# A change to a kernel

A Trainium2 kernel in raw Bass. Each change is traced through the code before it is run; then its result is given, and at the end why.

## The inputs

From the reference program:

~~~python
kernel_name = 'mk_conv_preact_d4_conv_nchw16_r4_534e66'
~~~

The reference program's inputs, by name, type and shape:

~~~text
x: float32 [8, 16, 32, 32]
L0_conv_W: float32 [4, 4, 48, 48, 3, 3]
L0_conv_b: float32 [4, 4, 48]
L1_conv_K: float32 [3, 3, 16, 16]
L3_conv_W: float32 [4, 4, 48, 48, 3, 3]
L3_conv_b: float32 [4, 4, 48]
~~~

## The kernel

This version passes the check below. Parts that the changes do not touch are left out, as marked.

~~~python
from contextlib import ExitStack
import numpy as np
import concourse.bass as bass
from concourse import mybir
F32 = mybir.dt.float32
F16 = mybir.dt.float16
ALU = mybir.AluOpType
ACT = mybir.ActivationFunctionType
AX = mybir.AxisListType
COLS, ROWS = 4, 4
N_GRID = COLS * ROWS
C = 16
RIGHT, UP, DOWN = range(3)
IMAGES, SIDE = 8, 32
HALVES = 2
NI = IMAGES // HALVES
PAIRS = SIDE // 2
PITCH = SIDE + 2
STORED = PAIRS + 1
PIX = PAIRS * SIDE
Q = 2 * C
TAPS = 6
NINE = 9
W_SCALE = 256.0
GN_EPS = 1e-05
BANKS = 8
# ... lines 27 to 31 left out
NOT_PACKED = [(3, 1), (3, 2)]
# ... lines 33 to 36 left out
BUSY_N = 256
# ... lines 38 to 54 left out
def scheme(c, r):
    plain = (c, r) in NOT_PACKED
# ... lines 57 to 72 left out
WEIGHTS = {
# ... lines 74 to 92 left out
CONV = (-1, -1)
SETS = [("L0", c, r) for c, r in ORDER] + [("L1",) + CONV] + [("L3", c, r) for c, r in ORDER]
# ... lines 95 to 104 left out
def scheme_of(s):
    return IN_PLACE if s[0] == "L1" else scheme(*s[1:])
def jobs_in(c, r):
    if c <= 0:
        return [(0, 4, 1, k) for k in range(NI if c == 0 else 1)]
    return [(first, count, tiles, k) for first, count, tiles in PARTS[len(streams_out(c, r))] for k in range(NI // tiles)]
def images_in(c, r, k):
    if c == 0:
        return [k]
    _, _, tiles, n = jobs_in(c, r)[k]
    return [t * (NI // tiles) + n for t in range(tiles)]
def lanes_of(c, r, stream, b):
# ... lines 117 to 119 left out
    if c == 0:
        return [(t, 1, Q * ((t + item_of(r, stream)) % 4), t) for t in range(NI)]
    slot = 0
    for first, count, tiles in PARTS[len(outs)]:
        each = NI // tiles
        if first <= outs.index(stream) < first + count:
            return [(t * each, each, 128 // tiles * t + Q * (outs.index(stream) - first), slot) for t in range(tiles)]
# ... lines 127 to 130 left out
    return sorted(streams_out(0, r), reverse=True)
def size_of(s):
    return {IN_PLACE: "first", THREE_PACKED: "heavy"}.get(scheme_of(s), "light")
def program_order():
    def grid(first):
# ... lines 136 to 142 stand in the diff
    if st[0] != "cell":
        return 1
    return 0 if joint(SETS[st[1]]) and st[2] == 1 else len(jobs_in(*SETS[st[1]][1:]))
def build(nc, x, weights, biases, consts, out):
    with ExitStack() as ctx:
        def sb(name, shape, dt):
            return ctx.enter_context(nc.sbuf_tensor(name, shape, dt))
        def sem(name):
            return ctx.enter_context(nc.semaphore(name))
        res = sb("res", [128, HALVES, PIX], F32)
        inp = [[sb(f"inp{b}{r}", [128, NI, 2, STORED, PITCH], F16) for r in range(ROWS)] for b in range(HALVES)]
        cell_rows = [[sb(f"cell_out{b}{k}", [128, 1 + NI * 2 * STORED, PITCH], F16) for k in range(2)] for b in range(HALVES)]
        cell_out = [[t[:, 1:].rearrange("p (i e a) x -> p i e a x", i=NI, e=2) for t in ts] for ts in cell_rows]
        normed_rows = [sb(f"normed16_{b}", [128, 1 + 2 * STORED, PITCH], F16) for b in range(HALVES)]
        normed16 = [t[:, 1:].rearrange("p (e a) x -> p e a x", e=2) for t in normed_rows]
        normed = sb("normed", [128, HALVES, PIX], F32)
        zeros = sb("zeros", [128, BUSY_N], F16)
        warm = sb("warm", [128, 1], F32)
        act_out = sb("act_out", [128, T_RING, PIX], F32)
        raw = sb("raw", [128, RAW_RING, RAW_WIDTH], F32)
        w16 = {size: [sb(f"w16_{size}{n}", [128, SIZES[size]], F16) for n in range(SLOTS[size])] for size in SIZES}
# ... lines 164 to 187 stand in the diff
        raw_high = sem("raw_high")
        weights_ready = sem("weights_ready")
        zeroed = sem("zeroed")
        pads_zeroed = sem("pads_zeroed")
        zeros_ready = sem("zeros_ready")
        sums_ready = sem("sums_ready")
        act_bank_read = sem("act_bank_read")
        dve_bank_read = [sem(f"dve_bank_read{b}") for b in range(HALVES)]
        high_done = sem("high_done")
        cell_written = sem("cell_written")
        dve_step = sem("dve_step")
# ... lines 199 to 204 stand in the diff
        high_split = sem("high_split")
        normed_ready = sem("normed_ready")
        low_split = sem("low_split")
        stored = sem("stored")
        shifts_moved = [sem(f"shifts_moved{b}") for b in range(HALVES)]
        packed_early = sem("packed_early")
        packed = sem("packed")
        dve_shift_done = sem("dve_shift_done")
        act_shift_done = sem("act_shift_done")
        dve_moved = sem("dve_moved")
        act_moved = sem("act_moved")
        pool_moved = {(b, r): sem(f"pool_moved{b}_{r}") for b in range(HALVES) for r in range(ROWS)}
        moved = {(b, r, s): sem(f"moved{b}_{r}_{s}") for b in range(HALVES) for r in range(ROWS) for s in range(3)}
# ... lines 218 to 226 stand in the diff
        feeds = {0: 0, 1: N_GRID, 3: N_GRID + 1}
        entries = [(feeds[n], b) for n in feeds for b in range(HALVES)]
        halves = {b: [st for st in program if st[0] == "cell" and st[2] == b] for b in range(HALVES)}
        def arrival(b, r, s):
            return pool_moved[b, r] if s == RIGHT else moved[b, r, s]
        def moves(st, queue="sp"):
            _, i, h = st
            _, c, r = SETS[i]
            source = cell_out[h][cell_no[st] % 2].rearrange("p i e a x -> p i e (a x)")
            found = []
            for s in sorted(streams_out(c, r), key=[DOWN, UP, RIGHT].index):
                tc, tr = target(c, r, s)
                if not jobs[st] or tc == COLS or tc == 0 or (queue == "pool") != (s == RIGHT) or s in copied(c, r):
                    continue
                quad = places(tc, tr, s)[0][1]
                for b in range(HALVES) if joint(SETS[i]) else [h]:
                    goal = inp[b][tr].rearrange("p i e a x -> p i e (a x)")
                    for image, each, lane, slot in lanes_of(c, r, s, b):
                        for par in range(2):
                            p = lane + C * par
                            d = Q * quad + C * par
                            length = 2 * each * STORED * PITCH - par * PITCH
                            give, take = (v.rearrange("p i e x -> p (i e x)") for v in
                                          (source[p:p + C, slot:slot + each], goal[d:d + C, image:image + each]))
# ... lines 251 to 253 left out
        def copies(st, engine):
            _, i, b = st
            _, c, r = SETS[i]
            source = cell_out[b][cell_no[st] % 2]
# ... lines 258 to 273 left out
        for st in packing:
            n, (_, c, r) = cells.index(st), SETS[st[1]]
            def newest(streams):
                sources = [{RIGHT: (c - 1, r), UP: (c - 1, r + 1), DOWN: (c, r - 1)}[s] for s in streams]
# ... lines 278 to 299 left out
        for n, st in enumerate(late):
# ... lines 301 to 309 left out
        for st in cells:
            _, i, b = st
            _, c, r = SETS[i]
            if (c, r) != (0, 0):
                for s in streams_in(c, r) if c else []:
# ... lines 315 to 321 left out
                    else:
                        signal = arrival(b, r, s)
                        arrivals[st, s].append((signal, totals[signal.name]))
            for s in streams_out(c, r):
                tc, tr = target(c, r, s)
                for signal in [arrival(h, tr, s) for h in range(HALVES)] if tc < COLS else []:
# ... lines 328 to 331 left out
                    left.setdefault(st, []).append((signal, totals[signal.name]))
            if st in copied_before:
                left.setdefault(st, []).extend((done, copied_before[st] + 1) for _, done in copiers.values())
        high_no = {}
        for st in cells:
            if SETS[st[1]][1:] not in HIGH_ON_ACT + [(COLS - 1, ROWS - 1)]:
                for j in jobs[st]:
                    high_no[j] = len(high_no) + 1
        def written(st):
            return emptied[jobs[st][-1]][1]
        splits = [0, 1] + [i for at in AFTER for i in AFTER[at]]
        split_no = {i: n + 1 for n, i in enumerate(splits)}
        home, user, slot_of = {}, {}, {}
        for i in splits:
            size = size_of(SETS[i])
            n = len([o for o in home if size_of(SETS[o]) == size])
            home[i] = w16[size][n % SLOTS[size]]
# ... lines 349 to 352 left out
        def _(sp):
            def load_weights(p):
                i = splits[p]
                rows, blocks, _ = WEIGHTS[scheme_of(SETS[i])]
                width = blocks * width_of(SETS[i])
                if p >= RAW_RING:
                    sp.wait_ge(weights_ready, p - RAW_RING + 1)
                sp.dma_start(raw[0:rows, p % RAW_RING, 0:width], weights[i, 0:rows, 0:width]).then_inc(
                    raw_loaded[p % RAW_RING], 16)
# ... lines 362 to 367 stand in the diff
                load_weights(p)
            ahead = RAW_RING
            for at, st in enumerate(cells):
                while at and ahead < len(splits) and split_no[splits[ahead - RAW_RING]] <= 2 + len(
                        [i for o in cells[:at] for i in AFTER.get(o[1:], [])]):
# ... lines 373 to 375 left out
                for k, signal, source, to in moves(st):
                    if k > bank_no:
                        sp.wait_ge(cell_written, emptied[jobs[st][k]][1])
                    bank_no = k
                    sp.dma_start(to, source).then_inc(signal, 16)
                if bank_no < len(jobs[st]) - 1:
                    sp.wait_ge(cell_written, written(st))
            for b in range(HALVES):
                sp.dma_start(out[b], res[:, b, :]).then_inc(stored, 16)
# ... lines 385 to 392 stand in the diff
            last.then_inc(zeroed, 1)
            for k in range(2):
                for b in range(HALVES):
                    pool.memset(cell_rows[b][k][:, :, 0:PITCH:PITCH - 1], 0.0)
                    last = pool.memset(cell_rows[b][k][:, 0:1 + NI * 2 * STORED:STORED, 1:1 + SIDE], 0.0)
            last.then_inc(zeroed, 1)
            def move_shifts(st):
                _, i, b = st
                r = SETS[i][2]
                for signal, count in arrivals[st, RIGHT]:
                    pool.wait_ge(signal, count)
                source = inp[b][r][0:Q, :, 0].rearrange("p i a x -> p i (a x)")
                for dx in range(3):
                    to = shifts[b, r][Q * dx:Q * dx + Q].rearrange("p i a x -> p i (a x)")
                    n = STORED * PITCH - dx
                    pool.dma_start(to[:, :, 0:n], source[:, :, dx:dx + n]).then_inc(shifts_moved[b], 16)
            for st in cells:
# ... lines 410 to 412 left out
                for k, signal, source, to in moves(st, "pool"):
                    if k > last_k:
                        pool.wait_ge(cell_written, emptied[jobs[st][k]][1])
                    last_k = k
                    pool.dma_start(to, source).then_inc(signal, 16)
        @block.tensor
        def _(pe):
            def conv(st, k):
                _, i, b = st
                n_out = set_shape(SETS[i])[1]
                first, count, tiles, _ = jobs_in(*SETS[i][1:])[k]
                m = count * Q
                r = SETS[i][2]
                steps = products(scheme_of(SETS[i]))
                j = jobs[st][k]
                for n, (rows, plane, off, dx, block_no) in enumerate(steps):
                    if k == 0 and n == 0 and scheme_of(SETS[i]) == TWO_PACKED:
                        pe.wait_ge(packed, pack_no[st] - 1)
                    if k == 0 and st in pack_no and plane == 1 and steps[n - 1][1] != 1:
                        pe.wait_ge(packed, pack_no[st])
                    for t, image in enumerate(images_in(*SETS[i][1:], k)):
                        p, w = 128 // tiles * t, (block_no * n_out + first) * Q
                        source = shifts[b, r][0:rows, image] if plane == 2 else inp[b][r][0:rows, image, plane]
                        last = pe.matmul(bank[j % BANKS][p:p + m, :],
                                         home[i][0:rows, w:w + m],
                                         source[:, off:off + PAIRS, dx:dx + SIDE],
# ... lines 439 to 444 stand in the diff
                entered = (i, b) in entries
                both = joint(SETS[i])
# ... lines 447 to 457 stand in the diff
                        keep_busy(jobs[st][0], ENTRY_BUSY.get(i, 0) if b == 0 else 0)
                    pe.wait_ge(raw_high, split_no[i])
                for n, (_, plane, off, dx, block_no) in list(enumerate(steps))[begin:end]:
                    if n == NINE:
                        pe.wait_ge(weights_ready, split_no[i])
                    for t, lanes in enumerate(tiles):
                        if entered:
# ... lines 465 to 467 left out
                            if t == 0 and plane == 1 and steps[n - 1][1] == 0:
                                pe.wait_ge(low_split, entries.index((i, b)) + 1)
                            sources = [normed_rows[b]]
                        else:
                            rows = 1 + (2 * t + plane) * STORED
                            for o in above:
                                if n == 0:
                                    pe.wait_ge(high_done, high_no[jobs[o][t]])
                                if plane == 1 and steps[n - 1][1] == 0:
                                    pe.wait_ge(cell_written, emptied[jobs[o][t]][1])
# ... lines 478 to 490 stand in the diff
            def statistic(st, data):
                _, n, b = st
                j = jobs[st][0]
                if j >= BANKS:
                    pe.wait_ge(*emptied[j - BANKS])
                pe.wait_ge(stat_ready[b], 2 * n + (1 if st[0] == "mean" else 2))
                pe.matmul(bank[j % BANKS][:, 0:1], deviator if st[0] == "mean" else averager, data, start=True, stop=True).then_inc(sums_ready, 1)
            def group_mean(n, b):
                statistic(("mean", n, b), own[:, b, 0:1])
            def group_var(n, b):
                statistic(("var", n, b), share[:, b:b + 1])
# ... lines 502 to 507 stand in the diff
                j = jobs[st][0]
                pe.wait_ge(*emptied[j - BANKS])
                keep_busy(j, n)
            def grid_cell(st):
                _, i, b = st
                if scheme_of(SETS[i]) == IN_PLACE:
                    if jobs[st]:
                        conv_in_place(st)
                    return
                for k, j in enumerate(jobs[st]):
                    pe.wait_ge(*emptied[j - BANKS])
                    if k == 0:
# ... lines 520 to 522 left out
                        for s in streams_in(*SETS[i][1:]):
                            for signal, count in arrivals[st, s]:
                                pe.wait_ge(signal, count)
                        if st in early_no:
                            pe.wait_ge(packed_early, early_no[st])
                        if st in shift_no:
                            pe.wait_ge(shifts_moved[b], shift_no[st])
# ... lines 530 to 538 stand in the diff
            conv_in_place(cells[0], 14)
            group_var(0, 1)
            conv_in_place(cells[0])
            for st in cells[1:2 * N_GRID - 1]:
                grid_cell(st)
            conv0, conv1 = [("conv", N_GRID, b) for b in range(HALVES)]
            root0, root1 = cells[2 * N_GRID:2 * N_GRID + 2]
            busy_before(("mean", 1, 0), 10)
# ... lines 547 to 558 stand in the diff
            group_var(2, 0)
            conv_in_place(conv1, 21)
            partner_sums(("gates", 2, 0))
            conv_in_place(conv1)
            busy_before(("mean", 3, 0), 18)
            group_mean(3, 0)
            busy_before(("var", 3, 0), 4)
            group_var(3, 0)
            busy_before(("mean", 2, 1), 4)
            group_mean(2, 1)
            busy_before(("var", 2, 1), 4)
            group_var(2, 1)
            conv_in_place(root0, 12)
            partner_sums(("gates", 2, 1))
            conv_in_place(root0)
            busy_before(("mean", 3, 1), 6)
            group_mean(3, 1)
            busy_before(("var", 3, 1), 4)
            group_var(3, 1)
            busy_before(root1, 8)
            for st in cells[2 * N_GRID + 1:]:
                grid_cell(st)
        def copier(eng, copy, name):
            shift_done, done = copiers[name]
            def shift(st, k):
                if st in copied_before:
                    eng.wait_ge(cell_written, emptied[jobs[st][k]][1])
                    for (to, source), _ in copies(st, name):
                        last = copy(to, source)
                    last.then_inc(shift_done, 1)
            def even_rows(st, k):
                if st in copied_before:
                    eng.wait_ge(shift_done, copied_before[st] + 1)
                    for _, (to, source) in copies(st, name):
                        last = copy(to, source)
                    last.then_inc(done, 1)
            return shift, even_rows
        @block.scalar
        def _(act):
            shift, even_rows = copier(act, act.copy, "act")
            def weights_high(i):
                rows, blocks, _ = WEIGHTS[scheme_of(SETS[i])]
# ... lines 601 to 603 left out
                if user[i] is not None:
                    kind = "conv" if SETS[user[i]][0] == "L1" else "cell"
                    act.wait_ge(sums_ready, (jobs[kind, user[i], HALVES - 1] or jobs[kind, user[i], 0])[-1] + 1)
                act.activation(home[i][0:rows, 0:width], raw[0:rows, p % RAW_RING, 0:width], ACT.Copy,
                               scale=W_SCALE).then_inc(raw_high, 1)
            def zero_pads(b, r):
                pad = zeros[:, 0:2 * PITCH].rearrange("p (e x) -> p e x", e=2).unsqueeze(1).broadcast_to([128, NI, 2, PITCH])
                for plane in range(2):
                    last = act.copy(inp[b][r][:, :, plane, 0:STORED:PAIRS, :], pad)
                if (b, r) in shifts:
                    last = act.copy(shifts[b, r][:, :, 0:STORED:PAIRS, :], pad[0:3 * Q])
                return last
# ... lines 616 to 629 stand in the diff
            def evacuate(st):
                _, i, b = st
                _, c, r = SETS[i]
                col = 4 * ((0 if i < N_GRID else N_GRID) + c * ROWS + r)
                part = [k if c == 0 else int(first > 0) for k, (first, _, _, _) in enumerate(jobs_in(c, r))]
                high_too = (c, r) in HIGH_ON_ACT
                if high_too:
                    for signal, count in left.get(halves[b][cell_no[st] - 2], []):
                        act.wait_ge(signal, count)
                for k, j in enumerate(jobs[st]):
                    act.wait_ge(sums_ready, j + 1)
                    if high_too:
                        act.activation(cell_out[b][cell_no[st] % 2][:, k, 0, 0:PAIRS, 1:1 + SIDE],
                                       bank[j % BANKS][:, :].rearrange("p (a x) -> p a x", a=PAIRS), ACT.Relu,
                                       bias=bias[:, col + part[k]:col + part[k] + 1], scale=1.0 / W_SCALE)
                    n = emptied[j][1] - 1
                    if n >= T_RING:
                        act.wait_ge(cell_written, n - T_RING + 1)
                    act.activation(act_out[:, n % T_RING, :], bank[j % BANKS][:, :], ACT.Relu,
                                   bias=bias[:, col + part[k]:col + part[k] + 1], scale=1.0 / W_SCALE).then_inc(act_bank_read, 1)
                shift(st, k)
                even_rows(st, k)
            def grid_cell(st):
                if jobs[st]:
# ... lines 654 to 660 stand in the diff
            act.wait_ge(zeros_ready, 1)
# ... lines 662 to 669 stand in the diff
                last = zero_pads(1, r)
            last.then_inc(pads_zeroed, 1)
            square_root(0, 1)
            weights_high(1)
            act.wait_ge(biases_loaded, 16)
            for st in cells[:2 * N_GRID - 1]:
                grid_cell(st)
            square_root(1, 0)
            high_part(1, 0)
            grid_cell(cells[2 * N_GRID - 1])
# ... lines 680 to 688 stand in the diff
            high_part(3, 1)
            for i in AFTER[cells[2 * N_GRID][1:]]:
                weights_high(i)
            for st in cells[2 * N_GRID + 1:]:
                grid_cell(st)
        @block.vector
        def _(dve):
            done = [0]
            def step(ins):
                done[0] += 1
                ins.then_inc(dve_step, 1)
                dve.wait_ge(dve_step, done[0])
            def weights_low(i):
                _, blocks, lows = WEIGHTS[scheme_of(SETS[i])]
                m = width_of(SETS[i])
                size = SIZES[size_of(SETS[i])]
                f, w = (v.rearrange("p (k m) -> p k m", m=m) for v in (raw[:, (split_no[i] - 1) % RAW_RING, 0:blocks * m],
                                                                       home[i][:, 0:size // m * m]))
                dve.wait_ge(raw_high, split_no[i])
                for lanes, loaded, to in lows:
                    last = dve.scalar_tensor_tensor(w[lanes, to], f[lanes, loaded], W_SCALE, w[lanes, loaded],
                                                    ALU.mult, ALU.subtract)
                last.then_inc(weights_ready, 1)
# ... lines 712 to 718 stand in the diff
            def group_var(n, b):
                j = jobs["mean", n, b][0]
                own_column = slice(b, b + 1)
                dve.wait_ge(sums_ready, j + 1)
                dve.scalar_tensor_tensor(share[:, own_column], bank[j % BANKS][:, 0:1], bank[j % BANKS][:, 0:1],
                                         own[:, b, 1:2], ALU.mult, ALU.add).then_inc(stat_ready[b], 1)
                dve.tensor_tensor(mean[:, own_column], own[:, b, 0:1], bank[j % BANKS][:, 0:1],
                                  ALU.subtract).then_inc(dve_bank_read[b], 1)
                dve.wait_ge(dve_bank_read[b], emptied[j][1])
            def group_scale(n, b):
                j = jobs["var", n, b][0]
                column = slice(b, b + 1)
                dve.wait_ge(root_ready[b], n + 1)
                step(dve.reciprocal(inverse[:, column], root[:, column]))
                dve.wait_ge(spread_ready[b], n + 1)
                dve.scalar_tensor_tensor(ratio[:, column], inverse[:, column], inverse[:, column],
                                         spread[:, column], ALU.mult, ALU.mult).then_inc(dve_bank_read[b], 1)
                dve.wait_ge(dve_bank_read[b], emptied[j][1])
                step(dve.scalar_tensor_tensor(scale[:, column], ratio[:, column], 0.75, inverse[:, column],
                                              ALU.add, ALU.mult))
            def group_centre(b):
                column = slice(b, b + 1)
                dve.scalar_tensor_tensor(centre[:, column], mean[:, column], -1.0, scale[:, column],
                                         ALU.mult, ALU.mult).then_inc(centre_ready[b], 1)
            def low_part(n, b):
                e = entries.index((feeds[n], b)) + 1
                t = normed[:, b, :].rearrange("p (a x) -> p a x", a=PAIRS)
                dve.wait_ge(high_split, e)
# ... lines 747 to 754 stand in the diff
                t = normed[:, b, :].rearrange("p (a x) -> p a x", a=PAIRS)
                high = normed16[b][:, 0, 0:PAIRS, 1:1 + SIDE]
                dve.wait_ge(zeroed, 1)
                dve.tensor_copy(high, t).then_inc(high_split, 1)
# ... lines 759 to 776 stand in the diff
                                  ALU.subtract, ALU.mult).then_inc(rowsum_ready[b], 1)
# ... lines 778 to 784 stand in the diff
                dve.wait_ge(sums_ready, j + 1)
                total = bank[j % BANKS][:, 0:SIDE].unsqueeze(1).broadcast_to([128, PAIRS, SIDE])
                dve.tensor_tensor(pr, t, total, ALU.mult).then_inc(dve_bank_read[b], 1)
                dve.wait_ge(dve_bank_read[b], emptied[j][1])
# ... lines 789 to 795 stand in the diff
                    r = SETS[i][2]
                    to = inp[b][r]
                    ins = streams_in(*SETS[i][1:])
                    waits = ins[1:2] if which == "early" else ins[-1:] if len(ins) == 3 else ins
                    for s in waits:
                        for signal, count in arrivals[st, s]:
                            dve.wait_ge(signal, count)
# ... lines 803 to 806 left out
                    else:
                        for plane in planes:
                            dve.tensor_copy(to[2 * Q:4 * Q, :, plane, 0:PAIRS],
                                            to[0:2 * Q, :, plane, 1:STORED]).then_inc(packed, 1)
            def cell(st):
                _, i, b = st
                last_cell = SETS[i][1:] == (COLS - 1, ROWS - 1)
                n = cell_no[st]
                if not jobs[st]:
# ... lines 816 to 818 left out
                if n >= 2:
                    for signal, count in left.get(halves[b][n - 2], []):
                        dve.wait_ge(signal, count)
# ... lines 822 to 824 left out
                for k, j in enumerate(jobs[st]):
# ... lines 826 to 829 left out
                    dve.wait_ge(act_bank_read, m + 1)
                    if last_cell:
                        dve.tensor_tensor(res[:, b, :], res[:, b, :], t, ALU.add).then_inc(cell_written, 1)
# ... lines 833 to 853 left out
            def grid_cell(st):
                cell(st)
                for i in AFTER.get(st[1:], []):
                    weights_low(i)
            stats(0, 0)
            group_mean(0, 0)
            group_var(0, 0)
            stats(0, 1)
# ... lines 862 to 868 left out
            for st in cells[:2 * N_GRID - 1]:
                grid_cell(st)
            stats(1, 0)
            group_mean(1, 0)
            pack(cells[2 * N_GRID - 2], 0, [0])
            group_var(1, 0)
            pack(cells[2 * N_GRID - 2], 0, [1])
            group_scale(1, 0)
            group_centre(0)
            step(normalise(0))
            low_part(1, 0)
            grid_cell(cells[2 * N_GRID - 1])
            stats(1, 1)
            group_mean(1, 1)
            group_var(1, 1)
# ... lines 884 to 890 stand in the diff
            group_var(2, 0)
            row_sums(0)
            group_scale(2, 0)
            token_sums(0)
# ... lines 895 to 903 stand in the diff
            group_var(2, 1)
            row_sums(1)
            group_scale(2, 1)
            token_sums(1, meanwhile=0)
            gates(1)
            stats(3, 1)
# ... lines 910 to 913 left out
            step(normalise(1))
            low_part(3, 1)
            for st in cells[2 * N_GRID:]:
                grid_cell(st)
    return nc
def to_lanes(x):
    v = x.reshape(HALVES, NI, C, PAIRS, 2, SIDE).transpose(0, 1, 4, 2, 3, 5)
    return np.ascontiguousarray(v.reshape(HALVES, 128, PIX))
def from_lanes(v):
    v = v.reshape(HALVES, NI, 2, C, PAIRS, SIDE).transpose(0, 1, 3, 4, 2, 5)
    return np.ascontiguousarray(v.reshape(IMAGES, C, SIDE, SIDE))
def in_place_set(w, outs, slots=NI):
    v = np.zeros((NI, 2, C, 3, 3, slots, 2, C), w.dtype)
    for t in range(NI):
        for n, o in enumerate(outs):
            part = w[o * C:o * C + C]
# ... lines 930 to 936 left out
def weight_set(w, outs, how):
    n_in = w.shape[1] // C
    v = np.zeros((n_in, 2, C, 3, 2, len(outs), 2, C), w.dtype)
    for g, o in enumerate(outs):
        part = w[o * C:o * C + C].reshape(C, n_in, C, 3, 3)
# ... lines 942 to 954 left out
        return np.concatenate([a, b, c], axis=1)
# ... lines 956 to 959 left out
def kernel(x, L0_conv_W, L0_conv_b, L1_conv_K, L3_conv_W, L3_conv_b):
    import concourse.bacc as bacc
    from concourse.bass_utils import run_bass_kernel_spmd
    x, k1 = np.asarray(x), np.asarray(L1_conv_K)
    grids = {"L0": (np.asarray(L0_conv_W), np.asarray(L0_conv_b)), "L3": (np.asarray(L3_conv_W), np.asarray(L3_conv_b))}
    weights = np.zeros((len(SETS), 128, RAW_WIDTH), np.float32)
    biases = np.zeros((128, 8 * N_GRID), np.float32)
    for i, (layer, c, r) in enumerate(SETS):
        n_in, n_out = set_shape(SETS[i])
        if layer == "L1":
            w = k1.reshape(C, 3, 3, C).transpose(3, 0, 1, 2)
            outs = [0]
        else:
            outs = streams_out(c, r)
            w = grids[layer][0][c, r][:, :n_in * C]
            lanes = np.stack([grids[layer][1][c, r].reshape(3, C)[o] for o in outs])
            at = 4 * ((0 if layer == "L0" else N_GRID) + c * ROWS + r)
            if c == 0:
                outs = items(r)
                lanes = np.stack([grids[layer][1][c, r].reshape(3, C)[o] for o in outs] + [np.zeros(C, np.float32)] * (4 - n_out))
                for t in range(NI):
                    turned = np.concatenate([lanes[0:2]] * 2) if joint(SETS[i]) else np.roll(lanes, t, axis=0)
                    biases[:, at + t] = np.repeat(turned[:, None], 2, axis=1).reshape(-1)
            for n, (first, count, tiles) in enumerate(PARTS[n_out] if c else []):
                biases[:, at + n] = np.tile(np.repeat(lanes[first:first + count, None], 2, axis=1).reshape(-1), tiles)
        how = scheme_of(SETS[i])
        v = in_place_set(w, outs, width_of(SETS[i]) // Q) if how == IN_PLACE else weight_set(w, outs, how)
        weights[i, :v.shape[0], :v.shape[1]] = v
    lane = np.arange(128)
    image, parity, channel = lane // Q, lane // C % 2, lane % C
# ... lines 990 to 1000 stand in the diff
    out = nc.dram_tensor("x_out", (HALVES, 128, PIX), F32, kind="ExternalOutput").ap()
    build(nc, *args, out)
    result = run_bass_kernel_spmd(nc, [arrays], core_ids=[0])
    return from_lanes(result.results[0]["x_out"])
~~~

## The check

Each version is built for the chip and then run in the instruction-level simulator with its race detector on. The run must end, and the outputs must be finite and agree with the reference within bounds. A version can fail by a data race, a semaphore race, a deadlock, NaN or inf, wrong values, a read of memory that it has not written, or a refusal by the build. The simulator fills memory that was never written with NaN and refuses most reads of bytes that still belong to an earlier tile.

## Change 1, to the kernel above

~~~diff
--- before.py
+++ after.py
@@ -136,7 +136,7 @@
         return [("cell", first + ORDER.index((c, r)), b) for c, r, b in GRID]
     entry = [("mean", 0, 0), ("var", 0, 0), ("mean", 0, 1), ("var", 0, 1)]
     middle = [("mean", 1, 0), ("var", 1, 0), ("cell", N_GRID - 1, 1), ("mean", 1, 1), ("var", 1, 1), ("conv", N_GRID, 0),
-              ("mean", 2, 0), ("var", 2, 0), ("gates", 2, 0), ("conv", N_GRID, 1), ("mean", 3, 0), ("var", 3, 0),
+              ("conv", N_GRID, 1), ("mean", 2, 0), ("var", 2, 0), ("gates", 2, 0), ("mean", 3, 0), ("var", 3, 0),
               ("mean", 2, 1), ("var", 2, 1), ("gates", 2, 1), ("cell", N_GRID + 1, 0), ("mean", 3, 1), ("var", 3, 1)]
     return entry + grid(0)[:-1] + middle + grid(N_GRID + 1)[1:]
 def jobs_of(st):
@@ -164,24 +164,27 @@
         shifts = {(b, r): sb(f"shifts{b}{r}", [3 * Q, NI, STORED, PITCH], F16)
                   for b in range(HALVES) for r in range(1, ROWS - 1)}
         bias = sb("bias", [128, 8 * COLS * ROWS], F32)
-        const = sb("const", [128, 385], F32)
-        averager, partner, row_mask = const[:, 0:128], const[:, 128:256], const[:, 256:257]
-        deviator = const[:, 257:385]
+        const = sb("const", [128, 513], F32)
+        deviator, row_mask, averager, partner = const[:, 0:128], const[:, 128:129], const[:, 129:257], const[:, 257:385]
+        residual_diag = const[:, 385:513]
         stat6 = sb("stat6", [128, HALVES, 6], F32)
         own = sb("own", [128, HALVES, 2], F32)
         mean, share, spread, ratio, root, inverse, scale = (
             sb(name, [128, HALVES], F32) for name in
             ("mean", "share", "spread", "ratio", "root", "inverse", "scale"))
         centre = sb("centre", [128, HALVES], F32)
-        eps4 = sb("eps4", [128, 1], F32)
-        eps16 = sb("eps16", [128, 1], F32)
+        eps4 = sb("eps4", [128, 2], F32)
+        eps16 = sb("eps16", [128, 2], F32)
         rowsum = sb("rowsum", [128, HALVES, SIDE], F32)
         tokens = sb("tokens", [128, HALVES, SIDE], F32)
         mean16 = sb("mean16", [128, HALVES], F32)
         prod = sb("prod", [128, HALVES, PIX], F32)
+        summed = sb("summed", [128, HALVES, PIX], F32)
         gate = sb("gate", [128, HALVES, PAIRS], F32)
         bank = [ctx.enter_context(nc.psum_tensor(f"bank{i}", [128, PIX], F32)) for i in range(BANKS)]
         x_loaded = [sem(f"x_loaded{b}") for b in range(HALVES)]
+        deviator_loaded = sem("deviator_loaded")
+        averager_loaded = sem("averager_loaded")
         consts_loaded = sem("consts_loaded")
         biases_loaded = sem("biases_loaded")
         raw_loaded = [sem(f"raw_loaded{i}") for i in range(RAW_RING)]
@@ -199,6 +202,8 @@
         stat_ready = [sem(f"stat_ready{b}") for b in range(HALVES)]
         centre_ready = [sem(f"centre_ready{b}") for b in range(HALVES)]
         root_ready = [sem(f"root_ready{b}") for b in range(HALVES)]
+        rows_summed = [sem(f"rows_summed{b}") for b in range(HALVES)]
+        summed_ready = [sem(f"summed_ready{b}") for b in range(HALVES)]
         spread_ready = [sem(f"spread_ready{b}") for b in range(HALVES)]
         rowsum_ready = [sem(f"rowsum_ready{b}") for b in range(HALVES)]
         stats_done = [sem(f"stats_done{b}") for b in range(HALVES)]
@@ -218,9 +223,9 @@
         program = program_order()
         order = [(st, k) for st in program for k in range(jobs_of(st))]
         jobs = {st: [j for j, (o, _) in enumerate(order) if o == st] for st in program}
-        emptied, counts = {}, {signal.name: 0 for signal in (act_bank_read, *dve_bank_read)}
+        emptied, counts = {}, {signal.name: 0 for signal in (act_bank_read, *dve_bank_read, *summed_ready)}
         for st in program:
-            signal = act_bank_read if st[0] == "cell" else dve_bank_read[st[2]]
+            signal = act_bank_read if st[0] == "cell" else (summed_ready if st[0] == "conv" else dve_bank_read)[st[2]]
             for j in jobs[st]:
                 counts[signal.name] += 1
                 emptied[j] = (signal, counts[signal.name])
@@ -362,6 +367,7 @@
             sp.dma_start(res[:, 0, :], x[0]).then_inc(x_loaded[0], 16)
             sp.dma_start(res[:, 1, :], x[1]).then_inc(x_loaded[1], 16)
             sp.dma_start(bias[:, :], biases).then_inc(biases_loaded, 16)
+            sp.dma_start(const[:, 257:513], consts[:, 257:513]).then_inc(consts_loaded, 16)
             for b in range(HALVES):
                 sp.wait_ge(x_loaded[b], 16)
             for p in range(1, RAW_RING):
@@ -385,8 +391,10 @@
             sp.wait_ge(stored, 16 * HALVES)
         @block.gpsimd
         def _(pool):
-            pool.memset(eps4[:, :], 0.25 * GN_EPS)
-            pool.memset(eps16[:, :], -0.0625 * GN_EPS)
+            pool.memset(eps4[:, 0:1], 0.25 * GN_EPS)
+            pool.memset(eps4[:, 1:2], 0.25 * GN_EPS * W_SCALE ** 2)
+            pool.memset(eps16[:, 0:1], -0.0625 * GN_EPS)
+            pool.memset(eps16[:, 1:2], -0.0625 * GN_EPS * W_SCALE ** 2)
             pool.memset(zeros[:, :], 0.0).then_inc(zeros_ready, 1)
             for b in range(HALVES):
                 last = pool.memset(normed_rows[b][:, :, :], 0.0)
@@ -439,6 +447,8 @@
                                          start=n == 0, stop=n == len(steps) - 1)
                 last.then_inc(sums_ready, 1)
             emitted = {}
+            def free_bank(j):
+                pe.wait_ge(*emptied[j - BANKS])
             def conv_in_place(st, end=3 * NINE):
                 _, i, b = st
                 r = SETS[i][2]
@@ -447,11 +457,12 @@
                 above = [next(o for o in halves[h] if SETS[o[1]] == (SETS[i][0], 0, r - 1))
                          for h in (range(HALVES) if both else [b])] if not entered else []
                 steps = products(IN_PLACE)
-                tiles = [slice(0, 128)] if SETS[i] == ("L1",) + CONV else [slice(Q * t, Q * t + Q) for t in range(NI)]
+                plain = SETS[i] == ("L1",) + CONV
+                tiles = [slice(0, 128)] if plain else [slice(Q * t, Q * t + Q) for t in range(NI)]
                 begin = emitted.get(st, 0)
                 emitted[st] = end
                 if begin == 0:
-                    for j in jobs[st]:
+                    for j in [] if plain else jobs[st]:
                         if j >= BANKS:
                             pe.wait_ge(*emptied[j - BANKS])
                     if st[0] == "cell" and entered:
@@ -478,13 +489,35 @@
                             sources = [cell_rows[o[2]][cell_no[o] % 2] for o in above]
                         first = rows + off - 1
                         m = 2 * Q if both else 4 * Q
-                        for part, source in enumerate(sources):
-                            last = pe.matmul(bank[jobs[st][t] % BANKS][m * part:m * part + m, :],
-                                             home[i][lanes, block_no * m:block_no * m + m],
-                                             source[lanes, first:first + PAIRS, dx:dx + SIDE],
-                                             start=n == 0, stop=n == len(steps) - 1)
+                        if plain:
+                            y = bank[jobs[st][0] % BANKS][:, :].rearrange("p (a x) -> p a x", a=PAIRS)
+                            w = block_no * m
+                            source = normed_rows[b]
+                            pe.matmul(y[:, 0:PAIRS - 1, 0:SIDE - 1], home[i][:, w:w + m],
+                                      source[:, first:first + PAIRS - 1, dx:dx + SIDE - 1], start=False, stop=False)
+                            for p in range(0, m, Q):
+                                last = pe.matmul(y[p:p + C, PAIRS - 1, 0:SIDE - 1], home[i][:, w + p:w + p + C],
+                                                 source[:, first + PAIRS - 1, dx:dx + SIDE - 1],
+                                                 start=False, stop=False)
+                            if n == len(steps) - 1:
+                                last = pe.matmul(bank[jobs[st][0] % BANKS][:, :].rearrange("p (a x) -> p a x", x=BUSY_N), zeros[:, 0:m],
+                                                 zeros[:, :].unsqueeze(1).broadcast_to([128, PIX // BUSY_N, BUSY_N]),
+                                                 start=False, stop=True)
+                        else:
+                            for part, source in enumerate(sources):
+                                last = pe.matmul(bank[jobs[st][t] % BANKS][m * part:m * part + m, :],
+                                                 home[i][lanes, block_no * m:block_no * m + m],
+                                                 source[lanes, first:first + PAIRS, dx:dx + SIDE],
+                                                 start=n == 0, stop=n == len(steps) - 1)
                         if n == len(steps) - 1:
                             last.then_inc(sums_ready, 1)
+            def residual(st):
+                _, i, b = st
+                j = jobs[st][0]
+                free_bank(j)
+                pe.wait_ge(consts_loaded, 16)
+                pe.wait_ge(stats_done[b], 2)
+                pe.matmul(bank[j % BANKS][:, :], residual_diag, res[:, b, :], start=True, stop=False)
             def keep_busy(j, n):
                 for _ in range(n):
                     pe.matmul(bank[j % BANKS][:, 0:BUSY_N], zeros[:, 0:128], zeros[:, :], start=True, stop=True)
@@ -502,6 +535,7 @@
             def partner_sums(st):
                 j, b = jobs[st][0], st[2]
                 pe.wait_ge(*emptied[j - BANKS])
+                pe.wait_ge(consts_loaded, 16)
                 pe.wait_ge(rowsum_ready[b], 1)
                 pe.matmul(bank[j % BANKS][:, 0:SIDE], partner, tokens[:, b, :], start=True, stop=True).then_inc(sums_ready, 1)
             def busy_before(st, n):
@@ -530,9 +564,10 @@
                     conv(st, k)
             pe.wait_ge(zeros_ready, 1)
             keep_busy(BANKS - 1, 16)
-            pe.wait_ge(consts_loaded, 16)
+            pe.wait_ge(deviator_loaded, 16)
             group_mean(0, 0)
             keep_busy(BANKS - 1, 2)
+            pe.wait_ge(averager_loaded, 16)
             group_var(0, 0)
             keep_busy(BANKS - 1, 2)
             group_mean(0, 1)
@@ -547,12 +582,14 @@
             group_mean(1, 0)
             busy_before(("var", 1, 0), 3)
             group_var(1, 0)
+            residual(conv0)
             grid_cell(cells[2 * N_GRID - 1])
             conv_in_place(conv0, 12)
             group_mean(1, 1)
             conv_in_place(conv0, 15)
             group_var(1, 1)
             conv_in_place(conv0)
+            residual(conv1)
             conv_in_place(conv1, 9)
             group_mean(2, 0)
             conv_in_place(conv1, 12)
@@ -616,14 +653,18 @@
             def square_root(n, b):
                 j = jobs["var", n, b][0]
                 act.wait_ge(sums_ready, j + 1)
-                act.activation(root[:, b:b + 1], bank[j % BANKS][:, 0:1], ACT.Sqrt, bias=eps4[:, 0:1],
+                act.activation(root[:, b:b + 1], bank[j % BANKS][:, 0:1], ACT.Sqrt, bias=eps4[:, n == 2:1 + (n == 2)],
                                scale=0.25).then_inc(root_ready[b], 1)
-                act.activation(spread[:, b:b + 1], bank[j % BANKS][:, 0:1], ACT.Identity, bias=eps16[:, 0:1],
+                act.activation(spread[:, b:b + 1], bank[j % BANKS][:, 0:1], ACT.Identity, bias=eps16[:, n == 2:1 + (n == 2)],
                                scale=-0.0625).then_inc(spread_ready[b], 1)
             def high_part(n, b):
                 act.wait_ge(centre_ready[b], 1 if n == 1 else 2)
                 act.activation(normed16[b][:, 0, 0:PAIRS, 1:1 + SIDE], res[:, b, :].rearrange("p (a x) -> p a x", a=PAIRS),
                                ACT.Identity, bias=centre[:, b:b + 1], scale=scale[:, b:b + 1]).then_inc(high_split, 1)
+            def copy_sums(st):
+                _, _, b = st
+                act.wait_ge(rows_summed[b], 1)
+                act.activation(summed[:, b, :], bank[jobs[st][0] % BANKS][:, :], ACT.Identity).then_inc(summed_ready[b], 1)
             def full_part(b):
                 act.activation(normed[:, b, :], res[:, b, :], ACT.Identity, bias=centre[:, b:b + 1],
                                scale=scale[:, b:b + 1]).then_inc(normed_ready, 1)
@@ -654,7 +695,8 @@
                     evacuate(st)
                 for i in AFTER.get(st[1:], []):
                     weights_high(i)
-            act.dma_start(const[:, :], consts).then_inc(consts_loaded, 16)
+            act.dma_start(const[:, 0:129], consts[:, 0:129]).then_inc(deviator_loaded, 16)
+            act.dma_start(const[:, 129:257], consts[:, 129:257]).then_inc(averager_loaded, 16)
             rows, blocks, _ = WEIGHTS[scheme_of(SETS[0])]
             act.dma_start(raw[0:rows, 0, 0:blocks * width_of(SETS[0])],
                           weights[0, 0:rows, 0:blocks * width_of(SETS[0])]).then_inc(raw_loaded[0], 16)
@@ -662,8 +704,8 @@
             act.activation(warm[:, :], zeros[:, 0:1], ACT.Sqrt)
             for r in range(2):
                 zero_pads(0, r)
+            square_root(0, 0)
             weights_high(0)
-            square_root(0, 0)
             for r in range(2, ROWS):
                 zero_pads(0, r)
             for r in range(ROWS):
@@ -680,9 +722,11 @@
             square_root(1, 1)
             high_part(1, 1)
             square_root(2, 0)
+            copy_sums(("conv", N_GRID, 0))
             square_root(3, 0)
             high_part(3, 0)
             square_root(2, 1)
+            copy_sums(("conv", N_GRID, 1))
             full_part(0)
             evacuate(cells[2 * N_GRID])
             square_root(3, 1)
@@ -712,7 +756,12 @@
             def stats(n, b):
                 if n == 0:
                     dve.wait_ge(x_loaded[b], 16)
-                dve.bn_stats(stat6[:, b, :], res[:, b, :]).then_inc(stats_done[b], 1)
+                source = res[:, b, :]
+                if n == 2:
+                    j = jobs["conv", N_GRID, b][0]
+                    dve.wait_ge(sums_ready, j + 1)
+                    source = bank[j % BANKS][:, :]
+                dve.bn_stats(stat6[:, b, :], source).then_inc(stats_done[b], 1)
             def group_mean(n, b):
                 dve.wait_ge(stats_done[b], n + 1)
                 dve.bn_aggr(own[:, b, :], stat6[:, b, :]).then_inc(stat_ready[b], 1)
@@ -747,8 +796,8 @@
                 dve.tensor_tensor(normed16[b][:, 1, 0:PAIRS, 1:1 + SIDE], t, normed16[b][:, 0, 0:PAIRS, 1:1 + SIDE],
                                   ALU.subtract).then_inc(low_split, 1)
                 dve.wait_ge(low_split, e)
-            def normalise(b):
-                return dve.tensor_scalar(normed[:, b, :], res[:, b, :], mean[:, b:b + 1], scale[:, b:b + 1],
+            def normalise(b, source=res):
+                return dve.tensor_scalar(normed[:, b, :], source[:, b, :], mean[:, b:b + 1], scale[:, b:b + 1],
                                          ALU.subtract, ALU.mult)
             def enter(n, b, meanwhile=None):
                 step(normalise(b))
@@ -759,18 +808,9 @@
                 if meanwhile is not None:
                     weights_low(meanwhile)
                 low_part(n, b)
-            def conv_add(st):
-                b, j = st[2], jobs[st][0]
-                y = bank[j % BANKS][:, :].rearrange("p (a x) -> p a x", a=PAIRS)
-                r = res[:, b, :].rearrange("p (a x) -> p a x", a=PAIRS)
-                dve.wait_ge(sums_ready, j + 1)
-                step(dve.scalar_tensor_tensor(r[:, 0:PAIRS - 1, 0:SIDE - 1], y[:, 0:PAIRS - 1, 0:SIDE - 1],
-                                              1.0 / W_SCALE, r[:, 0:PAIRS - 1, 0:SIDE - 1], ALU.mult, ALU.add))
-                dve.scalar_tensor_tensor(r[:, PAIRS - 1, 0:SIDE - 1], y[:, PAIRS - 1, 0:SIDE - 1], row_mask,
-                                         r[:, PAIRS - 1, 0:SIDE - 1], ALU.mult, ALU.add).then_inc(dve_bank_read[b], 1)
-                dve.wait_ge(dve_bank_read[b], emptied[j][1])
             def row_sums(b):
-                dve.tensor_reduce(rowsum[:, b, :], res[:, b, :].rearrange("p (a x) -> p x a", a=PAIRS), AX.X, ALU.add)
+                y = bank[jobs["conv", N_GRID, b][0] % BANKS][:, :].rearrange("p (a x) -> p x a", a=PAIRS)
+                dve.tensor_reduce(rowsum[:, b, :], y, AX.X, ALU.add).then_inc(rows_summed[b], 1)
                 step(dve.tensor_scalar(mean16[:, b:b + 1], mean[:, b:b + 1], float(PAIRS), None, ALU.mult))
             def token_sums(b, meanwhile=None):
                 dve.tensor_scalar(tokens[:, b, :], rowsum[:, b, :], mean16[:, b:b + 1], scale[:, b:b + 1],
@@ -778,7 +818,8 @@
                 if meanwhile is not None:
                     dve.wait_ge(normed_ready, 1)
                     low_part(3, meanwhile)
-                step(normalise(b))
+                dve.wait_ge(summed_ready[b], 1)
+                step(normalise(b, summed))
             def gates(b):
                 j = jobs["gates", 2, b][0]
                 t, pr = (v[:, b, :].rearrange("p (a x) -> p a x", a=PAIRS) for v in (normed, prod))
@@ -789,7 +830,7 @@
                 step(dve.tensor_reduce(gate[:, b, :], pr, AX.X, ALU.add))
                 dots = gate[:, b, :].unsqueeze(2).broadcast_to([128, PAIRS, SIDE])
                 step(dve.scalar_tensor_tensor(pr, dots, 0.0, t, ALU.is_gt, ALU.mult))
-                step(dve.tensor_tensor(res[:, b, :], res[:, b, :], prod[:, b, :], ALU.add))
+                step(dve.scalar_tensor_tensor(res[:, b, :], summed[:, b, :], 1.0 / W_SCALE, prod[:, b, :], ALU.mult, ALU.add))
             def pack(at, bank_no, planes=(0, 1)):
                 for which, st in packed_at.get((at, bank_no), []):
                     _, i, b = st
@@ -884,7 +925,6 @@
             group_scale(1, 1)
             group_centre(1)
             step(normalise(1))
-            conv_add(("conv", N_GRID, 0))
             stats(2, 0)
             group_mean(2, 0)
             low_part(1, 1)
@@ -895,9 +935,8 @@
             gates(0)
             stats(3, 0)
             group_mean(3, 0)
-            conv_add(("conv", N_GRID, 1))
+            stats(2, 1)
             group_var(3, 0)
-            stats(2, 1)
             group_mean(2, 1)
             group_scale(3, 0)
             group_centre(0)
@@ -990,11 +1029,12 @@
     same_image = image[:, None] == image[None, :]
     same_group = same_image & (channel[:, None] // 2 == channel[None, :] // 2)
     partners = same_image & (channel[:, None] % 8 == channel[None, :] % 8) & (channel[:, None] != channel[None, :])
-    consts = np.zeros((128, 385), np.float32)
-    consts[:, 0:128] = np.where(same_group, 0.25, 0.0)
-    consts[:, 128:256] = np.where(partners, 1.0, 0.0)
-    consts[:, 257:385] = np.eye(128, dtype=np.float32) - consts[:, 0:128]
-    consts[:, 256] = np.where(parity == 0, 1.0 / W_SCALE, 0.0)
+    consts = np.zeros((128, 513), np.float32)
+    consts[:, 129:257] = np.where(same_group, 0.25, 0.0)
+    consts[:, 257:385] = np.where(partners, 1.0, 0.0)
+    consts[:, 0:128] = np.eye(128, dtype=np.float32) - consts[:, 129:257]
+    consts[:, 128] = np.where(parity == 0, 1.0 / W_SCALE, 0.0)
+    consts[:, 385:513] = W_SCALE * np.eye(128, dtype=np.float32)
     arrays = {"x_in": to_lanes(x), "weights_in": weights, "biases_in": biases, "consts_in": consts}
     nc = bacc.Bacc("TRN2", target_bir_lowering=False, num_devices=1)
     args = [nc.dram_tensor(n, a.shape, F32, kind="ExternalInput").ap() for n, a in arrays.items()]
~~~

### Trace

1. Hunks in order.
 - `program_order`: `("conv", N_GRID, 1)` moves from after `("gates", 2, 0)` to just after `("conv", N_GRID, 0)`. Job numbers, banks (`j % BANKS`) and `emptied` change with it.
 - Buffers: `const` goes from 385 to 513 columns and is re-cut, `eps4` and `eps16` get a second column, `summed` is new, and so are `deviator_loaded` and `averager_loaded`.
 - Semaphores `rows_summed` and `summed_ready` are added. A conv bank is now emptied by `summed_ready[b]`.
 - SP loads `const[:, 257:513]`; ACT loads columns 0:129 and 129:257.
 - Pool runs four small memsets on `eps4` and `eps16`.
 - PE: `free_bank`, a plain branch of `conv_in_place` with `start=False`, `residual`, and new const waits.
 - ACT: `square_root` picks a column by `n == 2`, `copy_sums` is added, and `square_root(0, 0)` moves ahead of `weights_high(0)`.
 - DVE: `stats(2, b)` reads the conv bank, `row_sums` reads the bank, `conv_add` is removed, gates read `summed`, and `stats(2, 1)` moves.
 - Host: the `consts` columns are filled to match.

2. Constants. On the host, columns 0:128 hold the deviator, 128 the row mask, 129:257 the averager, 257:385 the partners and 385:513 the scaled identity. The device slices are the same. The deviator is computed from `consts[:, 129:257]` after that range is filled. PE waits `deviator_loaded` before `group_mean(0, 0)`, `averager_loaded` before `group_var(0, 0)`, and `consts_loaded` in `residual` and `partner_sums`. Each reader has its wait. `row_mask` has no printed reader left after `conv_add` goes.

3. Epsilon columns. `eps4[:, n == 2:1 + (n == 2)]` is `0:1` for n = 0, 1, 3 and `1:2` for n = 2, so both have width 1. Both columns are written by Pool ahead of the zeros memset that raises `zeros_ready`, and ACT runs `act.wait_ge(zeros_ready, 1)` before its first `square_root`. Each Pool core serves its own partitions in order, and the semaphore of the later memset covers all cores, so the earlier memsets are covered as well.

4. New operands. `residual` multiplies SBUF fp32 operands into 512 fp32 columns, which is one 2 KiB bank. `start=True` over 128 partitions covers the whole bank, so later `start=False` matmuls add, as the Trainium skill's PSUM page describes. The last-row matmuls start at partitions 0, 32, 64 and 96 with 16 rows each. The closing zero matmul has 2 × 256 columns. `bn_stats`, `tensor_reduce` and the ACT copy each take one PSUM tensor, which those engines may read. The growth of `summed` is 4096 bytes per partition and that of `const` 512. The total cannot be formed, because `RAW_WIDTH`, `T_RING` and `SIZES` are left out.

5. `residual(conv0)` sits before `grid_cell(cells[2 * N_GRID - 1])` on PE. Can its bank wait refer to a job not yet issued? Let the last cell have K jobs and let mean(1,0) be job a. Then var(1,0) is a+1, the cell starts at a+2, mean(1,1) is a+2+K, var(1,1) is a+3+K, and conv0 is a+4+K. The wait is on job a+K−4. The last cell adds `t` over all lanes into `res[:, b, :]` once per job, which fits K = 1, giving a−3, a job of an earlier cell. `stats_done[0] >= 2` comes from DVE `stats(1, 0)`, which runs before that cell on DVE. This wait is met.

6. `sums_ready` is one counter. Only PE raises it, once per job, and readers wait `j + 1`. The PE order must therefore equal the job order. Call conv0 job J. The new `middle` list reads `("conv", N_GRID, 0),` then `("conv", N_GRID, 1), ("mean", 2, 0), ("var", 2, 0), ("gates", 2, 0)`. So conv1 = J+1, mean(2,0) = J+2, var(2,0) = J+3, gates(2,0) = J+4.

7. The PE order after the change, from the hunk and the lines that follow it:
 - `conv_in_place(conv0)` finishes conv0;
 - `residual(conv1)`, with no increment;
 - `conv_in_place(conv1, 9)`;
 - `group_mean(2, 0)`;
 - `conv_in_place(conv1, 12)`;
 - `group_var(2, 0)`;
 - `conv_in_place(conv1, 21)`;
 - `partner_sums(("gates", 2, 0))`;
 - `conv_in_place(conv1)`.

 The PE calls were not reordered to match the list. Does conv1 raise `sums_ready` early? The increment is `if n == len(steps) - 1: last.then_inc(sums_ready, 1)`. The default end is `3 * NINE` = 27, and `if n == NINE:` waits for low weights at step 9, so steps reach beyond 9. The first call covers steps 0 to 8. The body of `products` is left out, but conv1 cannot finish in that first call if step 9 exists. With 27 steps the increment comes in the fourth call.

8. Counter by hand.
 - The jobs up to var(1,1) are issued in list order, so conv0's end makes `sums_ready` = J+1.
 - DVE `stats(2, 0)` waits `jobs["conv", N_GRID, 0][0] + 1` = J+1, which is met, and raises `stats_done[0]` to 3.
 - DVE `group_mean(2, 0)` waits 3, runs `bn_aggr`, and raises `stat_ready[0]` to 5 (two per earlier statistic, n = 0 and 1, plus this one).
 - PE `group_mean(2, 0)` waits `2 * n + 1` = 5, which is met, and raises `sums_ready` to J+2.

9. What does DVE do next? After `low_part(1, 1)` it reaches `group_var(2, 0)`. There `j = jobs["mean", 2, 0][0]` = J+2 and `dve.wait_ge(sums_ready, j + 1)` needs J+3. The counter stands at J+2. DVE stops before the instruction that raises `stat_ready[0]` to 6.

10. What does PE do next? It issues conv1 steps 9 to 11, with no increment when there are 27 steps, and then `group_var(2, 0)`. `statistic` runs `pe.wait_ge(stat_ready[b], 2 * n + 2)`, which needs 6. Only DVE's blocked `group_var(2, 0)` supplies it. PE waits for DVE and DVE waits for PE. No other engine raises either semaphore: `sums_ready` is raised in PE code only, and `stat_ready` in DVE's `group_mean` and `group_var`.

11. Could conv1's increment lie in the second call, `conv_in_place(conv1, 12)`, and fill the gap? That needs at most 12 steps. conv0 is cut at 12, then 15, then the rest, and `cells[0]` at 14, with end 27, so the list has more than 15 steps. In the earlier version the job order conv0, mean, var, gates, conv1 agreed with conv1 ending after the gates, which supports 27. The gap stays open.

12. Remaining places. ACT stops in `square_root(2, 0)` at var(2,0)'s count J+4, so `copy_sums` never runs. The DVE moves of `stats(2, 1)` and the reads of `summed` lie after the stop. `square_root(0, 0)` ahead of `weights_high(0)` waits only for var(0,0), which PE issues before any weight is needed.

13. Weighing. The cycle in steps 9 and 10 holds on every schedule, since it rests on counts and on two in-order instruction streams. Nothing traced ahead of it reads unordered or unwritten bytes. The space total is the one unseen thing that could come earlier. The forecast is a deadlock at DVE `group_var(2, 0)` against PE `group_var(2, 0)`, because the job list moved conv1 ahead of three jobs that PE still issues first.

Verdict before the run: it deadlocks (chance of passing: 3 in 100).

### Result

The version deadlocked.

~~~text
DeadlockException: Deadlock detected!
simulate(): machine quiescent with 54 timeline(s) still parked — deadlock:
  core 0 I-288: parked on SemWait { wait: SyncWait { sync_type: semaphore, id: 119, ant_name: Some("cell_written"), wait_mode: sem_ge_imm, wait_value: Some(80), wait_reg: None }, receive_overhead_ns: 0 }
  core 0 I-4042: parked on SemWait { wait: SyncWait { sync_type: semaphore, id: 121, ant_name: Some("stat_ready0"), wait_mode: sem_ge_imm, wait_value: Some(6), wait_reg: None }, receive_overhead_ns: 29 }
~~~

## Trying a fix

Steps 9 and 10 found it: the park on `stat_ready0` at 6 is PE's `group_var(2, 0)`. The `cell_written` park is a follower. The moved list entry is the slip; `("conv", N_GRID, 1)` must again follow the gates, because PE finishes it there.

~~~diff
--- before.py
+++ after.py
@@ -137,5 +137,5 @@
     entry = [("mean", 0, 0), ("var", 0, 0), ("mean", 0, 1), ("var", 0, 1)]
     middle = [("mean", 1, 0), ("var", 1, 0), ("cell", N_GRID - 1, 1), ("mean", 1, 1), ("var", 1, 1), ("conv", N_GRID, 0),
-              ("conv", N_GRID, 1), ("mean", 2, 0), ("var", 2, 0), ("gates", 2, 0), ("mean", 3, 0), ("var", 3, 0),
+              ("mean", 2, 0), ("var", 2, 0), ("gates", 2, 0), ("conv", N_GRID, 1), ("mean", 3, 0), ("var", 3, 0),
               ("mean", 2, 1), ("var", 2, 1), ("gates", 2, 1), ("cell", N_GRID + 1, 0), ("mean", 3, 1), ("var", 3, 1)]
     return entry + grid(0)[:-1] + middle + grid(N_GRID + 1)[1:]
~~~

With J for conv0, mean, var and gates become J+1 to J+3 and conv1 J+4, the order PE issues. DVE's wait falls to J+2, which PE supplies. The new risk is the reuse of conv1's bank, likely by `root0`: PE then waits for `copy_sums`, whose `row_sums(1)` needs only mean(2,1). The build already fitted `summed`. A hidden race or value error past the deadlock remains possible. Chance of passing: 88 in 100.

The patched version passed the check.

The pass confirms that restoring the list position removes the deadlock, and no second fault showed; the patched version was not run on a chip. The patch cures the fault and gives up only conv1's earlier job number, keeping its split calls. Finishing conv1 on PE before `group_mean(2, 0)` is another place to mend, untried. "needs only mean(2,1)" is too narrow: `row_sums(1)` also follows `group_scale(3, 0)`, which waits for `root_ready`.

## Why change 1 failed

`sums_ready` is one counter that PE raises once per finished job, and every reader waits for `j + 1`, so the job list must match PE's finishing order. That rule comes from the code. Before the change the list had the gates ahead of conv1, as PE's calls do.

A chip would hang too: neither in-order stream can supply the other's count, and the Trainium skill's page on debugging hangs names unsatisfiable semaphore waits as a cause.

The trace in hindsight. The forecast was right and the cause is the real one. Steps 8 to 10 decided it, and they hold.

Steps 7 and 11 rested on the left-out body of `products` for the 27 steps; the deadlock fits conv1 not finishing in its second call. Step 5 took K = 1 with `PARTS` left out. Step 4 left the space total open: the build got as far as a simulator run, so space did not refuse it. The trace did not predict the `cell_written` wait, which the cycle needs no part of. It named no second fault, and the patched version showed none.

To carry over. When a job list that numbers a shared completion counter is reordered, compare it with the order in which the producing engine raises the counter, taking a job split over several calls at its last call. Then recount the wait of every reader of a job whose number changed: such a wait may ask for a count that cannot come, or may pass on another job's increment.
